# Four-layer graph network with graph, multi-head and edge-typed attention

A Trainium2 kernel in raw Bass, and a series of changes to it. Each change is traced through the code, then its result is given.

The kernel takes graphs two at a time, in `SLOTS` = 2 slots over `B // SLOTS` rounds, and sends each through four layers: graph attention, multi-head attention, edge-typed attention and graph attention again, each on normalised features with a residual. With D = 256 and N = 512, each of the eight PSUM banks holds one [128, 512] fp32 tile, and `place` deals the fills of a round over three rings of banks. `pe` fills the banks, `act` and `dve` read them, `pool` clamps the adjacency and finishes the scale and shift of the normalisation, and `sp` moves data to and from memory. Each bank has a `filled` and an `emptied` semaphore that rise through all rounds, and a wait compares them with the round number times the fills per round plus the fill's place in the round. The named signals between engines count in the same way.

## The inputs

The reference program's inputs, by name, type and shape:

~~~text
x: float32 [32, 512, 256]
adj: int32 [32, 512, 512]
L0_gnn_W: float32 [256, 256]
L0_gnn_a: float32 [512]
L1_gnn_Wq: float32 [256, 256]
L1_gnn_bq: float32 [256]
L1_gnn_Wk: float32 [256, 256]
L1_gnn_bk: float32 [256]
L1_gnn_Wv: float32 [256, 256]
L1_gnn_bv: float32 [256]
L1_gnn_Wo: float32 [256, 256]
L1_gnn_bo: float32 [256]
L2_gnn_a0: float32 [256]
L2_gnn_a1: float32 [256]
L2_gnn_a2: float32 [256]
L2_gnn_a3: float32 [256]
L3_gnn_W: float32 [256, 256]
L3_gnn_a: float32 [1, 512]
~~~

## The kernel

This version passes the check below. Parts that the changes do not touch are left out, as marked.

~~~python
from contextlib import ExitStack
import concourse.bass as bass
from concourse import mybir
P = 128
SLOTS = 2
F32 = mybir.dt.float32
F16 = mybir.dt.float16
BF16 = mybir.dt.bfloat16
I16 = mybir.dt.int16
I32 = mybir.dt.int32
ALU = mybir.AluOpType
ACT = mybir.ActivationFunctionType
AX = mybir.AxisListType.X
MAX = bass.bass_isa.ReduceOp.max
EPS = 1e-5
SLOPE = 0.2
EDGE_FILL = -9e15
MASKED = -1e30
LOWEST = -3e38
EDGE_TYPES = 4
LAYERS = 4
GAT = (0, 3)
class Signal:
    def __init__(self, nc, ctx, name, per_round):
        self.sem = ctx.enter_context(nc.semaphore(name))
        self.per_round = per_round
    def wait(self, engine, rnd, k):
        engine.wait_ge(self.sem, rnd * self.per_round + k)
    def wait_second(self, engine, rnd, k, sem, value):
        second_wait(engine, sem, value, self.sem, rnd * self.per_round + k)
def second_wait(engine, sem, value, round_sem, round_value):
    if not isinstance(round_value, int):
        round_value = engine.to_reg(round_value)
    engine.wait_ge(sem, value)
    engine.wait_ge(round_sem, round_value)
class Bank:
    def __init__(self, nc, ctx, index, tensor):
        self.tensor = tensor
        self.filled = ctx.enter_context(nc.semaphore(f"bank{index}_filled"))
        self.emptied = ctx.enter_context(nc.semaphore(f"bank{index}_emptied"))
        self.per_round = 0
def gnn_stack_kernel(nc, x, adj, W0, a0_vec, Wq, bq, Wk, bk, Wv, bv, Wo, bo,
                     e0, e1, e2, e3, W3, a3_vec, out):
    B, N, D = x.shape
    H = 8
    HD = D // H
    NT = N // P
    DC = D // P
    ROUNDS = B // SLOTS
    HPG = P // HD
    GROUPS = H // HPG
    ITEMS = SLOTS * H
    QK_SCALE = float(HD) ** -0.5
# ... lines 54 to 57 left out
    with ExitStack() as ctx:
        def sb(name, shape, dt):
            return ctx.enter_context(nc.sbuf_tensor(name, shape, dt))
        def sem(name):
            return ctx.enter_context(nc.semaphore(name))
# ... lines 63 to 114 left out
        def flat32(t, s):
            return t[:, s].rearrange("p h n -> p (h n)").bitcast(F32)
# ... lines 117 to 122 left out
        banks = [Bank(nc, ctx, i, ctx.enter_context(nc.psum_tensor(f"bank{i}", [P, N], F32)))
                 for i in range(8)]
        RINGS = {"product": (0, 1, 2), "turned": (3, 4, 5), "mixed": (6, 7)}
        def attention_order():
            for i in range(ITEMS + 2):
                for t in range(NT):
                    if i < ITEMS:
                        yield "scores", i, t
                    if i >= 2:
                        yield "turn", i - 2, t
                if i >= 2 and (i - 2) % HPG == HPG - 1:
                    yield "mix", (i - 2) // HPG, 0
                if i >= 2 and (i - 2) % H == H - 1:
                    yield "project", (i - 2) // H, 0
# ... lines 137 to 177 left out
                            yield "turned", ("eprobs", s, j)
                    for s in slots:
                        for t in range(NT):
                            yield "mixed", ("emix", s, t)
        place, used = {}, {name: 0 for name in RINGS}
        for name, key in fills():
            bank = banks[RINGS[name][used[name] % len(RINGS[name])]]
            used[name] += 1
            place[key] = (bank, bank.per_round)
            bank.per_round += 1
        def await_empty(pe, rnd, key):
            bank, nth = place[key]
            pe.wait_ge(bank.emptied, rnd * bank.per_round + nth)
            return bank.tensor
        def await_filled(engine, rnd, key):
            bank, nth = place[key]
            engine.wait_ge(bank.filled, rnd * bank.per_round + nth + 1)
            return bank.tensor
        def await_chain_and_filled(engine, rnd, key, links):
            bank, nth = place[key]
            second_wait(engine, dve_chain, links, bank.filled, rnd * bank.per_round + nth + 1)
            return bank.tensor
        def await_read(engine, rnd, keys):
            last = {}
            for key in keys:
                bank, nth = place[key]
                last[id(bank)] = bank, nth
            for bank, nth in last.values():
                engine.wait_ge(bank.emptied, rnd * bank.per_round + nth + 1)
        def filled(key):
            return place[key][0].filled
        def emptied(key):
            return place[key][0].emptied
        def hT_keys(l, s):
            return [("hT", l, s, k) for k in range(DC)]
        consts_in = sem("consts_in")
        consts_made = sem("consts_made")
        consts_chain = sem("consts_chain")
        setup_filled = sem("setup_filled")
        setup_emptied = sem("setup_emptied")
        setup_done = sem("setup_done")
# ... lines 219 to 233 left out
        STACKED = 2 * GROUPS * HPG * 4 * 16
# ... lines 235 to 247 left out
        CONST_DMAS = 5 + 1 + 4 + 2 + 2 * GROUPS + EDGE_TYPES * DC
        block = ctx.enter_context(nc.Block())
        @block.sync
        def _(sp):
            def const(dst, src):
                sp.dma_start(dst, src).then_inc(consts_in, 16)
            def row(v, lo_, size):
                return v[lo_:lo_ + size].rearrange("(o d) -> o d", o=1).partition_broadcast(P).squeeze(1)
            for k, w in enumerate((Wq, Wk, Wv, Wo, W3)):
                const(ring[:, k // 2, 2 * (k % 2)].rearrange("p (c d) -> p c d", c=DC),
                      w.rearrange("(c p) d -> p c d", p=P))
            const(w0[:, :, :], W0.rearrange("(c p) e -> p c e", p=P))
            const(src_bc[:, 0], row(a0_vec, 0, D))
            const(dst_bc[:, 0], row(a0_vec, D, D))
            const(src_bc[:, 1], row(a3_vec, 0, D))
            const(dst_bc[:, 1], row(a3_vec, D, D))
            const(bv_bc[:, :], row(bv, 0, D))
            const(bo_bc[:, :], row(bo, 0, D))
            for f, b in enumerate((bq, bk)):
                for gr in range(GROUPS):
                    const(qk_bias[:, f * GROUPS + gr:f * GROUPS + gr + 1],
                          b[gr * P:(gr + 1) * P].rearrange("(p o) -> p o", o=1))
            for c, a in enumerate((e0, e1, e2, e3)):
                for k in range(DC):
                    const(edge_a[:, c, k:k + 1], a[k * P:(k + 1) * P].rearrange("(p o) -> p o", o=1))
            for s in slots:
                sp.dma_start(xs[:, s], x_nodes[s]).then_inc(x_in[s].sem, 16)
                sp.dma_start(adj_in[:, s], adj_rows[s]).then_inc(adj_in_sem[s].sem, 16)
            def one_round(rnd, last):
                for s in slots:
                    for f in range(2 * GROUPS):
                        split_ready.wait(sp, rnd, s * 2 * GROUPS + f + 1)
                        keys, gr = divmod(f, GROUPS)
                        stack = (qs, ks)[keys]
                        for quarter, part in enumerate(((hi, lo, hi, lo), (hi, hi, lo, lo))[keys]):
                            for hh in range(HPG):
                                sp.dma_start(stack[HD * quarter:HD * (quarter + 1), s, gr * HPG + hh],
                                             part[HD * hh:HD * (hh + 1), s, f]).then_inc(stacked[s].sem, 16)
                if not last:
                    for s in slots:
                        adj_ready.wait(sp, rnd, s + 1)
                        sp.dma_start(adj_in[:, s], adj_rows[rnd * SLOTS + (SLOTS + s)]).then_inc(adj_in_sem[s].sem, 16)
                for s in slots:
                    await_read(sp, rnd, [("gat", LAYERS - 1, s, t) for t in range(NT)])
                    sp.dma_start(out_nodes[rnd * SLOTS + s], hs[:, s]).then_inc(stored[s].sem, 16)
                    if not last:
                        sp.dma_start(xs[:, s], x_nodes[rnd * SLOTS + (SLOTS + s)]).then_inc(x_in[s].sem, 16)
            if ROUNDS > 1:
                with sp.Fori(0, ROUNDS - 1) as rnd:
                    one_round(rnd, False)
            one_round(ROUNDS - 1, True)
            for s in slots:
                stored[s].wait(sp, ROUNDS - 1, 16)
        @block.gpsimd
        def _(pool):
            nc.gpsimd.memset(ident[:, :], 0.0).then_inc(consts_chain, 1)
            nc.gpsimd.memset(identb[:, :], 0.0).then_inc(consts_chain, 1)
            nc.gpsimd.memset(ones[:, :], 1.0).then_inc(consts_made, 1)
            nc.gpsimd.memset(minus_half[:, :], -0.5).then_inc(consts_made, 1)
            for s in slots:
                nc.gpsimd.memset(wh[:, s, :, D:D + 1], 1.0).then_inc(consts_made, 1)
            pool.wait_ge(consts_chain, 2)
            for m in (ident, identb):
                nc.gpsimd.affine_select(out=m[:, :], in_=m[:, :], compare_op=ALU.not_equal, fill=1.0, base=0,
                                        pattern=[[-1, P]], channel_multiplier=1).then_inc(consts_made, 1)
            pool.wait_ge(setup_done, 2)
            def clamp_adjacency(rnd):
                for s in slots:
                    adj_in_sem[s].wait_second(pool, rnd, 16, consts_chain, 2)
                    adj_used.wait_second(pool, rnd, s + 1, consts_chain, 2)
                    nc.gpsimd.tensor_scalar(adjc[:, s].rearrange("p t n -> p (t n)"),
                                            adj_in[:, s].rearrange("p t n -> p (t n)"),
                                            5.0, -1.0, ALU.min, ALU.max).then_inc(adj_ready.sem, 1)
            def normalise(rnd, l, s):
                nonlocal links
                var_ready.wait(pool, rnd, l * SLOTS + s + 1)
                nc.gpsimd.tensor_tensor(rstd[:, s], veps[:, s], minus_half[:, :], ALU.pow).then_inc(pool_chain, 1)
                links += 1
                pool.wait_ge(pool_chain, links)
                nc.gpsimd.tensor_tensor(shift[:, s], negm[:, s], rstd[:, s], ALU.mult).then_inc(norm_ready.sem, 1)
            def one_round(rnd, last):
                nonlocal links
                links = 0
                pool.sem_clear(pool_chain)
                for l in range(LAYERS):
                    for s in slots:
                        normalise(rnd, l, s)
                    if l in GAT:
                        for s in slots:
                            k = GAT.index(l) * SLOTS + s
                            gm_ready.wait_second(pool, rnd, k + 1, consts_chain, 2)
                            nc.gpsimd.partition_all_reduce(gmax[:, s], gm[:, s], P, MAX).then_inc(gmax_ready.sem, 1)
                    if l == 1:
                        for s in slots:
                            h_ready.wait(pool, rnd, l * SLOTS + s + 1)
                            nc.gpsimd.tensor_tensor(xs[:, s], xs[:, s], bo_bc[:, :].unsqueeze(1).to_broadcast([P, NT, D]),
                                                    ALU.add).then_inc(bo_added.sem, 1)
                        for s in slots:
                            bank, nth = place[("scores", s * H + H - 1, NT - 1)]
                            second_wait(pool, consts_chain, 2, bank.filled, rnd * bank.per_round + nth + 1)
                            nc.gpsimd.memset(edge[s], EDGE_FILL).then_inc(edge_cleared.sem, 1)
                if not last:
                    clamp_adjacency(rnd + 1)
            links = 0
            pool.sem_inc(adj_used.sem, SLOTS)
            clamp_adjacency(0)
            if ROUNDS > 1:
                with pool.Fori(0, ROUNDS - 1) as rnd:
                    one_round(rnd, False)
            one_round(ROUNDS - 1, True)
        @block.scalar
        def _(act):
            act.wait_ge(consts_in, CONST_DMAS * 16)
            nc.scalar.mul(qk_bias[:, 0:GROUPS], qk_bias[:, 0:GROUPS], QK_SCALE).then_inc(setup_done, 1)
            act.wait_ge(setup_done, 2)
            def copy_out(rnd, key, dst, src=lambda bank: bank[:, :]):
                bank = await_filled(act, rnd, key)
                nc.scalar.copy(dst, src(bank)).then_inc(emptied(key), 1)
            def features(rnd, l, s):
                norm_ready.wait(act, rnd, l * SLOTS + s + 1)
                if l == 0:
                    stored[s].wait(act, rnd, 0)
                for t in range(NT):
                    last = nc.scalar.activation(hs[:, s, t], xs[:, s, t], ACT.Relu, bias=shift[:, s, t:t + 1],
                                                scale=rstd[:, s, t:t + 1])
                last.then_inc(h_ready.sem, 1)
            def gat(rnd, l):
                gi = GAT.index(l)
                for s in slots:
                    for j in range(NT // 2):
                        copy_out(rnd, ("wh", l, s, j), wh[:, s, 2 * j:2 * j + 2, 0:D],
                                 lambda bank: bank[:, :].rearrange("p (a d) -> p a d", a=2))
                for s in slots:
                    await_read(act, rnd, [("f", l, s)])
                    nc.scalar.activation(bcol[:, s], g[:, s], ACT.Exp, bias=ngmax[:, s, 0:1])
                    nc.scalar.activation(dcol[:, s], g[:, s], ACT.Exp, bias=ngmax[:, s, 1:2], scale=SLOPE)
                    nc.scalar.activation(z_hi[s], z_hi[s], ACT.Exp, scale=SLOPE - 1.0)
                    nc.scalar.activation(z_lo[s], z_lo[s], ACT.Exp, scale=1.0 - SLOPE).then_inc(rows_ready.sem, 1)
                    rows_ready.wait(act, rnd, gi * SLOTS + s + 1)
                    for j in range(NT):
                        nc.scalar.activation(pT[:, s, j], z_lo[s], ACT.Copy,
                                             scale=bcol[:, s, j:j + 1]).then_inc(outer_ready.sem, 1)
                if l == 0:
                    for s in slots:
                        await_read(act, rnd, [("gat", l, s, t) for t in range(NT)])
                        nc.scalar.activation(elu_exp[s], elu_exp[s], ACT.Exp).then_inc(elu_out.sem, 1)
            def attention(rnd):
                for s in slots:
                    for f in range(2 * GROUPS):
                        key = ("qk", s, f)
                        bank = await_filled(act, rnd, key)
                        if s * 2 * GROUPS + f >= 2:
                            split_ready.wait(act, rnd, s * 2 * GROUPS + f - 1)
                        nc.scalar.activation(qf[:, f % 2], bank[:, :], ACT.Identity, bias=qk_bias[:, f:f + 1],
                                             scale=QK_SCALE if f < GROUPS else 1.0).then_inc(emptied(key), 1)
                for i in range(ITEMS + 2):
                    for t in range(NT):
                        if 1 <= i < ITEMS + 1:
                            s, h = divmod(i - 1, H)
                            if t == 0:
                                scores_ready.wait(act, rnd, i)
                            last = nc.scalar.activation(ring[:, (i - 1) % 3, t], ring[:, (i - 1) % 3, t], ACT.Exp,
                                                        bias=negmax[:, s, h, t:t + 1], accum_out=den[:, s, t, h:h + 1])
                            if t == NT - 1:
                                last.then_inc(probs_ready.sem, 1)
                        if i >= 2 and t % 2 == 1:
                            if (i - 2) // HPG:
                                await_filled(act, rnd, ("heads", (i - 2) // HPG - 1))
                            copy_out(rnd, ("probs", i - 2, t), pT[:, (i - 2) % HPG, t])
                    if i >= 2 and (i - 2) % HPG == HPG - 1:
                        s, gr = divmod((i - 2) // HPG, GROUPS)
                        copy_out(rnd, ("heads", s * GROUPS + gr), hT[:, s, gr])
            def edges(rnd):
                for c in range(EDGE_TYPES):
                    for s in slots:
                        if c == 0:
                            await_read(act, rnd, hT_keys(2, s))
                        if c >= 2:
                            await_filled(act, rnd, ("edge", c - 2, s, NT - 1))
                        for k in range(DC):
                            last = nc.scalar.activation(ha[s][:, c % 2, k], hT[:, s, k], ACT.Copy,
                                                        scale=edge_a[:, c, k:k + 1])
                        last.then_inc(ha_ready.sem, 1)
                for s in slots:
                    edge_ready.wait(act, rnd, s + 1)
                    for t in range(NT):
                        last = nc.scalar.activation(edge[s][:, t], edge[s][:, t], ACT.Exp, bias=edge_neg[:, s, t:t + 1],
                                                    accum_out=edge_den[:, s, t:t + 1])
                    last.then_inc(edge_probs.sem, 1)
                for s in slots:
                    for j in range(1, NT, 2):
                        copy_out(rnd, ("eprobs", s, j), pT[:, s, j])
            with act.Fori(0, ROUNDS) as rnd:
                for s in slots:
                    for j in range(NT // 2):
                        copy_out(rnd, ("adj", s, j), adjT[:, s, 2 * j:2 * j + 2],
                                 lambda bank: bank[:, :].bitcast(BF16).rearrange("p (a n) -> p a n", a=2))
                for l in range(LAYERS):
                    for s in slots:
                        features(rnd, l, s)
                    for s in slots:
                        copy_out(rnd, ("hT", l, s, 1), hT[:, s, 1])
                    if l in GAT:
                        gat(rnd, l)
                    if l == 1:
# ... lines 453 to 456 left out
        def _(dve):
            links = 0
            def link(instruction):
                nonlocal links
                links += 1
                instruction.then_inc(dve_chain, 1)
                dve.wait_ge(dve_chain, links)
            raw = [ring[:, k // 2, 2 * (k % 2)].rearrange("p (c d) -> p c d", c=DC) for k in range(5)]
            dve.wait_ge(consts_in, CONST_DMAS * 16)
            dve.wait_ge(consts_made, 4 + SLOTS)
            for k, dst in enumerate((wqT, wkT, wvT, woT, w3T)):
                for c in range(DC):
                    n = k * DC + c
                    dve.wait_ge(setup_filled, n + 1)
                    nc.vector.tensor_copy(dst[:, c], banks[n % 2].tensor[:, 0:D]).then_inc(setup_emptied, 1)
            dve.wait_ge(setup_emptied, 5 * DC)
            junk = hT[:, 0].rearrange("p k (a d) -> p (k a) d", a=2)
# ... lines 474 to 483 left out
            def statistics(rnd, l, s):
                if l == 0:
                    x_in[s].wait(dve, rnd, 16)
                for t in range(NT):
                    last = nc.vector.bn_stats(stats[:, s, t], xs[:, s, t])
                link(last)
                for t in range(NT):
                    last = nc.vector.bn_aggr(mv[:, s, t], stats[:, s, t])
                link(last)
                nc.vector.tensor_scalar(negm[:, s], mv[:, s, :, 0], -1.0, None, ALU.mult)
                nc.vector.tensor_scalar(veps[:, s], mv[:, s, :, 1], EPS, None, ALU.add).then_inc(var_ready.sem, 1)
            def gat(rnd, l):
# ... lines 496 to 527 left out
                for s in slots:
                    gat_residual(rnd, l, s)
                    if l == 0:
                        elu_out.wait(dve, rnd, s + 1)
                        link(nc.vector.tensor_tensor(xs[:, s], xs[:, s], elu_exp[s], ALU.add))
                        statistics(rnd, 1, s)
            def gat_residual(rnd, l, s):
                for t in range(NT):
                    key = ("gat", l, s, t)
                    bank = await_filled(dve, rnd, key)
                    link(nc.vector.reciprocal(rcp[:, s, t:t + 1], bank[:, D:D + 1]))
                    if l == 0:
                        nc.vector.tensor_scalar(elu_pos[s][:, t], bank[:, 0:D], rcp[:, s, t:t + 1], 0.0, ALU.mult, ALU.max)
                        nc.vector.tensor_scalar(elu_exp[s][:, t], bank[:, 0:D], rcp[:, s, t:t + 1], 0.0, ALU.mult,
                                                ALU.min).then_inc(emptied(key), 1)
                    else:
                        nc.vector.scalar_tensor_tensor(out=hs[:, s, t], in0=bank[:, 0:D], scalar=rcp[:, s, t:t + 1],
                                                       in1=xs[:, s, t], op0=ALU.mult, op1=ALU.add).then_inc(emptied(key), 1)
                if l == 0:
                    await_read(dve, rnd, [("gat", l, s, t) for t in range(NT)])
                    link(nc.vector.scalar_tensor_tensor(out=xs[:, s], in0=elu_pos[s], scalar=-1.0, in1=xs[:, s],
                                                        op0=ALU.add, op1=ALU.add))
            def attention(rnd):
                for s in slots:
                    adj_ready.wait(dve, rnd, s + 1)
                    link(nc.vector.tensor_scalar(mask[:, s], adjc[:, s], 0.0, MASKED, ALU.is_equal, ALU.mult))
                    for f in range(2 * GROUPS):
# ... lines 555 to 558 left out
                    for j in range(NT // 2):
                        key = ("v", s, j)
                        bank = await_filled(dve, rnd, key)
                        nc.vector.tensor_tensor(wh[:, s, 2 * j:2 * j + 2, 0:D],
                                                bank[:, :].rearrange("p (a d) -> p a d", a=2),
                                                bv_bc[:, :].unsqueeze(1).to_broadcast([P, 2, D]),
                                                ALU.add).then_inc(emptied(key), 1)
                masks_made = links
                for i in range(ITEMS + 2):
                    for t in range(NT):
                        if i < ITEMS:
                            s, h = divmod(i, H)
                            if t == 0 and i >= 3:
                                await_chain_and_filled(dve, rnd, ("probs", i - 3, NT - 1), masks_made)
                            key = ("scores", i, t)
                            bank = await_chain_and_filled(dve, rnd, key, masks_made)
                            last = nc.vector.tensor_tensor_reduce(out=ring[:, i % 3, t], in0=bank[:, :],
                                                                  in1=mask[:, s, t], scale=1.0, scalar=LOWEST,
                                                                  op0=ALU.add, op1=ALU.max,
                                                                  accum_out=rowmax[:, s, t, h:h + 1])
                            last.then_inc(emptied(key), 1)
                        if i >= 2 and t % 2 == 0:
                            if (i - 2) // HPG:
                                await_filled(dve, rnd, ("heads", (i - 2) // HPG - 1))
                            key = ("probs", i - 2, t)
                            bank = await_filled(dve, rnd, key)
                            nc.vector.tensor_copy(pT[:, (i - 2) % HPG, t], bank[:, :]).then_inc(emptied(key), 1)
                    if i < ITEMS:
                        await_read(dve, rnd, [("scores", i, t) for t in range(NT)])
                        nc.vector.tensor_scalar(negmax[:, s, h], rowmax[:, s, :, h], -1.0, None,
                                                ALU.mult).then_inc(scores_ready.sem, 1)
                    if i >= 2 and (i - 2) % H == H - 1:
                        project(rnd, (i - 2) // H)
            def project(rnd, s):
                probs_ready.wait(dve, rnd, (s + 1) * H)
                link(nc.vector.scalar_tensor_tensor(out=den[:, s], in0=rowmax[:, s], scalar=MASKED / 2, in1=den[:, s],
                                                    op0=ALU.is_ge, op1=ALU.mult))
# ... lines 596 to 598 left out
                for gr in range(GROUPS):
                    await_read(dve, rnd, [("heads", s * GROUPS + gr)])
                    key = ("rden", s, gr)
                    bank = await_filled(dve, rnd, key)
                    nc.vector.tensor_tensor(hT[:, s, gr], hT[:, s, gr], bank[:, :], ALU.mult).then_inc(emptied(key), 1)
                bo_added.wait(dve, rnd, s + 1)
                for j in range(NT // 2):
                    key = ("wo", s, j)
                    bank = await_filled(dve, rnd, key)
                    nc.vector.tensor_tensor(xs[:, s, 2 * j:2 * j + 2], xs[:, s, 2 * j:2 * j + 2],
                                            bank[:, :].rearrange("p (a d) -> p a d", a=2), ALU.add).then_inc(emptied(key), 1)
                await_read(dve, rnd, [("wo", s, j) for j in range(NT // 2)])
                statistics(rnd, 2, s)
            def edges(rnd):
                for c in range(EDGE_TYPES):
                    for s in slots:
                        link(nc.vector.tensor_scalar(mask[:, s].bitcast(I16), adjc[:, s], float(c + 1), None, ALU.is_equal))
                        if c == EDGE_TYPES - 1:
                            dve.sem_inc(adj_used.sem, 1)
                        if c == 0:
                            edge_cleared.wait(dve, rnd, s + 1)
                        for t in range(NT):
                            key = ("edge", c, s, t)
                            bank = await_chain_and_filled(dve, rnd, key, links)
                            nc.vector.copy_predicated(edge[s][:, t], mask[:, s, t].bitcast(I16),
                                                      bank[:, :]).then_inc(emptied(key), 1)
                for s in slots:
                    await_read(dve, rnd, [("edge", EDGE_TYPES - 1, s, t) for t in range(NT)])
                    link(nc.vector.reduce_max(edge_max[:, s], edge[s], AX))
                    link(nc.vector.scalar_tensor_tensor(out=edge_neg[:, s], in0=edge_max[:, s], scalar=SLOPE,
                                                        in1=edge_max[:, s], op0=ALU.mult, op1=ALU.max))
                    link(nc.vector.tensor_scalar(edge_neg[:, s], edge_neg[:, s], -1.0, None, ALU.mult))
                    nc.vector.scalar_tensor_tensor(out=edge[s], in0=edge[s], scalar=SLOPE, in1=edge[s],
                                                   op0=ALU.mult, op1=ALU.max).then_inc(edge_ready.sem, 1)
                for s in slots:
                    for j in range(0, NT, 2):
                        key = ("eprobs", s, j)
                        bank = await_filled(dve, rnd, key)
                        nc.vector.tensor_copy(pT[:, s, j], bank[:, :]).then_inc(emptied(key), 1)
                for s in slots:
                    edge_probs.wait(dve, rnd, s + 1)
                    link(nc.vector.reciprocal(rcp[:, s], edge_den[:, s]))
                    for t in range(NT):
                        key = ("emix", s, t)
                        bank = await_filled(dve, rnd, key)
                        nc.vector.scalar_tensor_tensor(out=xs[:, s, t], in0=bank[:, 0:D], scalar=rcp[:, s, t:t + 1],
                                                       in1=xs[:, s, t], op0=ALU.mult, op1=ALU.add).then_inc(emptied(key), 1)
                    await_read(dve, rnd, [("emix", s, t) for t in range(NT)])
                    statistics(rnd, 3, s)
            with dve.Fori(0, ROUNDS) as rnd:
# ... lines 649 to 652 left out
                for l in range(LAYERS):
                    for s in slots:
                        key = ("hT", l, s, 0)
                        bank = await_filled(dve, rnd, key)
                        nc.vector.tensor_copy(hT[:, s, 0], bank[:, :]).then_inc(emptied(key), 1)
                    if l in GAT:
                        gat(rnd, l)
# ... lines 660 to 664 left out
        def _(pe):
            pe.wait_ge(consts_in, CONST_DMAS * 16)
            pe.wait_ge(consts_made, 4 + SLOTS)
            raw = [ring[:, k // 2, 2 * (k % 2)].rearrange("p (c d) -> p c d", c=DC) for k in range(5)]
            for k in range(5):
# ... lines 670 to 678 left out
            def turn(rnd, key, src):
                bank = await_empty(pe, rnd, key)
                for t in range(NT):
                    last = nc.tensor.transpose(bank[:, t * P:(t + 1) * P], src(t), ident[:, :])
                last.then_inc(filled(key), 1)
            def product(rnd, key, width, terms):
                bank = await_empty(pe, rnd, key)
                for a, sums in enumerate(terms):
                    for n, (lhsT, rhs) in enumerate(sums):
                        last = nc.tensor.matmul(bank[:, a * width:(a + 1) * width], lhsT, rhs,
                                                start=(n == 0), stop=(n == len(sums) - 1))
                last.then_inc(filled(key), 1)
            def project_nodes(rnd, key, s, j, w):
                product(rnd, key, D, [[(hT[:, s, k, t * P:(t + 1) * P], w[:, k]) for k in range(DC)]
                                      for t in (2 * j, 2 * j + 1)])
            def gat(rnd, l):
                gi = GAT.index(l)
                for s in slots:
                    await_read(pe, rnd, hT_keys(l, s))
                    product(rnd, ("f", l, s), N, [[(f_rep[:, gi, k], hT[:, s, k]) for k in range(DC)]])
                    for j in range(NT // 2):
                        project_nodes(rnd, ("wh", l, s, j), s, j, (w0, w3T)[gi])
                for s in slots:
                    gat_probs.wait(pe, rnd, gi * SLOTS + s + 1)
                    for t in range(NT):
                        product(rnd, ("gat", l, s, t), D + 1,
                                [[(pT[:, s, j, t * P:(t + 1) * P], wh[:, s, j]) for j in range(NT)]])
            def attention(rnd):
# ... lines 707 to 713 left out
                for what, i, t in attention_order():
                    if what == "scores":
                        s, h = divmod(i, H)
                        if h == 0 and t == 0:
                            stacked[s].wait(pe, rnd, STACKED)
                        product(rnd, ("scores", i, t), N, [[(qs[:, s, h, t * P:(t + 1) * P], ks[:, s, h])]])
                    if what == "turn":
                        if t == 0:
                            probs_ready.wait(pe, rnd, i + 1)
                        turn(rnd, ("probs", i, t), lambda q: ring[:, i % 3, q, t * P:(t + 1) * P])
                    if what == "mix":
                        s, gr = divmod(i, GROUPS)
                        key = ("heads", i)
                        bank = await_empty(pe, rnd, key)
                        await_read(pe, rnd, [("probs", i * HPG + hh, q) for hh in range(HPG) for q in range(NT)])
                        if gr == 0:
                            await_read(pe, rnd, [("v", s, j) for j in range(NT // 2)])
                        for q in range(NT):
                            for hh in range(HPG):
                                e = (gr * HPG + hh) * HD
                                last = nc.tensor.matmul(bank[hh * HD:(hh + 1) * HD, :], wh[:, s, q, e:e + HD], pT[:, hh, q],
                                                        start=(q == 0), stop=(q == NT - 1))
                        last.then_inc(filled(key), 1)
                    if what == "project":
                        rden_ready.wait(pe, rnd, i + 1)
                        for k in range(GROUPS):
                            turn(rnd, ("rden", i, k), lambda q: hs[:, i, q, k * P:(k + 1) * P])
                        await_read(pe, rnd, [("rden", i, k) for k in range(GROUPS)])
                        for j in range(NT // 2):
                            project_nodes(rnd, ("wo", i, j), i, j, woT)
            def edges(rnd):
                for c in range(EDGE_TYPES):
                    for s in slots:
                        if c == 0:
                            await_read(pe, rnd, hT_keys(2, s))
                        ha_ready.wait(pe, rnd, c * SLOTS + s + 1)
                        for t in range(NT):
                            product(rnd, ("edge", c, s, t), N,
                                    [[(ha[s][:, c % 2, k, t * P:(t + 1) * P], hT[:, s, k]) for k in range(DC)]])
                for s in slots:
                    edge_probs.wait(pe, rnd, s + 1)
                    for j in range(NT):
                        turn(rnd, ("eprobs", s, j), lambda q: edge[s][:, q, j * P:(j + 1) * P])
                for s in slots:
                    await_read(pe, rnd, [("eprobs", s, j) for j in range(NT)])
                    for t in range(NT):
                        product(rnd, ("emix", s, t), D,
                                [[(pT[:, s, j, t * P:(t + 1) * P], hs[:, s, j]) for j in range(NT)]])
            with pe.Fori(0, ROUNDS) as rnd:
                for s in slots:
                    adj_ready.wait(pe, rnd, s + 1)
                    for j in range(NT // 2):
                        key = ("adj", s, j)
                        bank = await_empty(pe, rnd, key)[:, :].bitcast(BF16)
                        for a in range(2):
                            for t in range(NT):
                                last = nc.tensor.transpose(bank[:, a * N + t * P:a * N + (t + 1) * P],
                                                           adjc[:, s, t, (2 * j + a) * P:(2 * j + a + 1) * P], identb[:, :])
                        last.then_inc(filled(key), 1)
                for l in range(LAYERS):
                    for s in slots:
                        h_ready.wait(pe, rnd, l * SLOTS + s + 1)
                        for k in range(DC):
                            turn(rnd, ("hT", l, s, k), lambda q: hs[:, s, q, k * P:(k + 1) * P])
# ... lines 778 to 783 left out
_INS = ["x", "adj", "L0_gnn_W", "L0_gnn_a", "L1_gnn_Wq", "L1_gnn_bq", "L1_gnn_Wk", "L1_gnn_bk", "L1_gnn_Wv", "L1_gnn_bv",
        "L1_gnn_Wo", "L1_gnn_bo", "L2_gnn_a0", "L2_gnn_a1", "L2_gnn_a2", "L2_gnn_a3", "L3_gnn_W", "L3_gnn_a"]
def kernel(**inputs):
# ... lines 787 to 791 left out
    for name in _INS:
# ... lines 793 to 796 left out
        args.append(nc.dram_tensor(f"in_{name}", a.shape, mybir.dt.from_np(a.dtype), kind="ExternalInput").ap())
    out = nc.dram_tensor("out", inputs["x"].shape, F32, kind="ExternalOutput").ap()
# ... lines 799 to 802 left out
~~~

## The check

Each version is built for the chip and then run in the instruction-level simulator with its race detector on. The run must end, and the outputs must be finite and agree with the reference within bounds. A version can fail by a data race (a PSUM bank conflict among them), a semaphore race, a deadlock, NaN or inf, wrong values, a read of memory that it has not written, or a refusal by the build. The simulator fills memory that was never written with NaN and refuses most reads of bytes that still belong to an earlier tile.

## Change 1, to the kernel above

~~~diff
--- before.py
+++ after.py
@@ -187,7 +187,7 @@
             bank.per_round += 1
         def await_empty(pe, rnd, key):
             bank, nth = place[key]
-            pe.wait_ge(bank.emptied, rnd * bank.per_round + nth)
+            pe.wait_ge(bank.emptied, rnd * bank.per_round + nth + 1)
             return bank.tensor
         def await_filled(engine, rnd, key):
             bank, nth = place[key]
@@ -203,7 +203,7 @@
                 bank, nth = place[key]
                 last[id(bank)] = bank, nth
             for bank, nth in last.values():
-                engine.wait_ge(bank.emptied, rnd * bank.per_round + nth + 1)
+                engine.wait_ge(bank.emptied, rnd * bank.per_round + nth + 2)
         def filled(key):
             return place[key][0].filled
         def emptied(key):
@@ -297,7 +297,7 @@
                     one_round(rnd, False)
             one_round(ROUNDS - 1, True)
             for s in slots:
-                stored[s].wait(sp, ROUNDS - 1, 16)
+                stored[s].wait(sp, ROUNDS - 1, 16 + 1)
         @block.gpsimd
         def _(pool):
             nc.gpsimd.memset(ident[:, :], 0.0).then_inc(consts_chain, 1)
@@ -366,7 +366,7 @@
             def features(rnd, l, s):
                 norm_ready.wait(act, rnd, l * SLOTS + s + 1)
                 if l == 0:
-                    stored[s].wait(act, rnd, 0)
+                    stored[s].wait(act, rnd, 1)
                 for t in range(NT):
                     last = nc.scalar.activation(hs[:, s, t], xs[:, s, t], ACT.Relu, bias=shift[:, s, t:t + 1],
                                                 scale=rstd[:, s, t:t + 1])
@@ -437,6 +437,8 @@
                 for s in slots:
                     for j in range(1, NT, 2):
                         copy_out(rnd, ("eprobs", s, j), pT[:, s, j])
+            for s in slots:
+                act.sem_inc(stored[s].sem, 1)
             with act.Fori(0, ROUNDS) as rnd:
                 for s in slots:
                     for j in range(NT // 2):
@@ -759,6 +761,8 @@
                     for t in range(NT):
                         product(rnd, ("emix", s, t), D,
                                 [[(pT[:, s, j, t * P:(t + 1) * P], hs[:, s, j]) for j in range(NT)]])
+            for bank in banks:
+                pe.sem_inc(bank.emptied, 1)
             with pe.Fori(0, ROUNDS) as rnd:
                 for s in slots:
                     adj_ready.wait(pe, rnd, s + 1)
~~~

Every bank's `emptied` and each `stored[s]` start one higher, and the thresholds in `await_empty`, `await_read`, `features` and the final `stored` wait rise by one. Two things are to be checked: whether every wait on an `emptied` semaphore counts the added one exactly once, and whether `stored[s]`, raised by both `act` and the stores, reaches each threshold only after the store it stands for.

`await_empty` and `await_read` are the two helpers that wait on `bank.emptied`, and `pe` adds one to each bank before its loop. Every fill adds one more when it is read. `await_empty` now needs `rnd * bank.per_round + nth + 1`, which is the added one plus the reads of all earlier fills. `await_read` needs `nth + 2`, which is the added one plus those reads and that of the named fill. The added one is counted exactly once in both, and the lowest threshold, 1, is supplied by `pe` itself.

`act` adds one to `stored[s]` before its loop, and each store adds 16. `features` in round `rnd` needs `rnd * 16 + 1`. The store of round `rnd` cannot be contributing yet, because `sp` first waits for the reads of `("gat", LAYERS - 1, s, t)`, three layers behind this call. So all 16 increments of every earlier store are needed. The final threshold is `(ROUNDS - 1) * 16 + 17`, the whole sum of `ROUNDS` stores and the added one. In round 0 the threshold is 1, already supplied by `act`.

Verdict: it passes the check.

Result: the version passed the check.

## Change 2, to the kernel above

~~~diff
--- before.py
+++ after.py
@@ -26,13 +26,6 @@
         self.per_round = per_round
     def wait(self, engine, rnd, k):
         engine.wait_ge(self.sem, rnd * self.per_round + k)
-    def wait_second(self, engine, rnd, k, sem, value):
-        second_wait(engine, sem, value, self.sem, rnd * self.per_round + k)
-def second_wait(engine, sem, value, round_sem, round_value):
-    if not isinstance(round_value, int):
-        round_value = engine.to_reg(round_value)
-    engine.wait_ge(sem, value)
-    engine.wait_ge(round_sem, round_value)
 class Bank:
     def __init__(self, nc, ctx, index, tensor):
         self.tensor = tensor
@@ -193,10 +186,6 @@
             bank, nth = place[key]
             engine.wait_ge(bank.filled, rnd * bank.per_round + nth + 1)
             return bank.tensor
-        def await_chain_and_filled(engine, rnd, key, links):
-            bank, nth = place[key]
-            second_wait(engine, dve_chain, links, bank.filled, rnd * bank.per_round + nth + 1)
-            return bank.tensor
         def await_read(engine, rnd, keys):
             last = {}
             for key in keys:
@@ -313,8 +302,8 @@
             pool.wait_ge(setup_done, 2)
             def clamp_adjacency(rnd):
                 for s in slots:
-                    adj_in_sem[s].wait_second(pool, rnd, 16, consts_chain, 2)
-                    adj_used.wait_second(pool, rnd, s + 1, consts_chain, 2)
+                    adj_in_sem[s].wait(pool, rnd, 16)
+                    adj_used.wait(pool, rnd, s + 1)
                     nc.gpsimd.tensor_scalar(adjc[:, s].rearrange("p t n -> p (t n)"),
                                             adj_in[:, s].rearrange("p t n -> p (t n)"),
                                             5.0, -1.0, ALU.min, ALU.max).then_inc(adj_ready.sem, 1)
@@ -335,7 +324,7 @@
                     if l in GAT:
                         for s in slots:
                             k = GAT.index(l) * SLOTS + s
-                            gm_ready.wait_second(pool, rnd, k + 1, consts_chain, 2)
+                            gm_ready.wait(pool, rnd, k + 1)
                             nc.gpsimd.partition_all_reduce(gmax[:, s], gm[:, s], P, MAX).then_inc(gmax_ready.sem, 1)
                     if l == 1:
                         for s in slots:
@@ -343,8 +332,7 @@
                             nc.gpsimd.tensor_tensor(xs[:, s], xs[:, s], bo_bc[:, :].unsqueeze(1).to_broadcast([P, NT, D]),
                                                     ALU.add).then_inc(bo_added.sem, 1)
                         for s in slots:
-                            bank, nth = place[("scores", s * H + H - 1, NT - 1)]
-                            second_wait(pool, consts_chain, 2, bank.filled, rnd * bank.per_round + nth + 1)
+                            await_filled(pool, rnd, ("scores", s * H + H - 1, NT - 1))
                             nc.gpsimd.memset(edge[s], EDGE_FILL).then_inc(edge_cleared.sem, 1)
                 if not last:
                     clamp_adjacency(rnd + 1)
@@ -568,10 +556,11 @@
                     for t in range(NT):
                         if i < ITEMS:
                             s, h = divmod(i, H)
+                            dve.wait_ge(dve_chain, masks_made)
                             if t == 0 and i >= 3:
-                                await_chain_and_filled(dve, rnd, ("probs", i - 3, NT - 1), masks_made)
+                                await_filled(dve, rnd, ("probs", i - 3, NT - 1))
                             key = ("scores", i, t)
-                            bank = await_chain_and_filled(dve, rnd, key, masks_made)
+                            bank = await_filled(dve, rnd, key)
                             last = nc.vector.tensor_tensor_reduce(out=ring[:, i % 3, t], in0=bank[:, :],
                                                                   in1=mask[:, s, t], scale=1.0, scalar=LOWEST,
                                                                   op0=ALU.add, op1=ALU.max,
@@ -619,7 +608,8 @@
                             edge_cleared.wait(dve, rnd, s + 1)
                         for t in range(NT):
                             key = ("edge", c, s, t)
-                            bank = await_chain_and_filled(dve, rnd, key, links)
+                            dve.wait_ge(dve_chain, links)
+                            bank = await_filled(dve, rnd, key)
                             nc.vector.copy_predicated(edge[s][:, t], mask[:, s, t].bitcast(I16),
                                                       bank[:, :]).then_inc(emptied(key), 1)
                 for s in slots:
~~~

The helpers that paired a chain wait with a round wait are removed; `pool` keeps only the round waits, and `dve` waits on `dve_chain` separately before `await_filled`. Two things are to be checked: whether `pool` has already met `consts_chain` at 2 wherever that wait is dropped, and whether round-dependent thresholds no longer passed through `to_reg` are still built and waited on correctly before each instruction.

`pool` raises `consts_chain` twice, with the memsets of `ident` and `identb`, and runs `pool.wait_ge(consts_chain, 2)` before `affine_select`, ahead of `clamp_adjacency(0)` and of the round loop. The semaphore that `one_round` clears is `pool_chain`, a different one. So at each place where the wait is dropped, `consts_chain` has already been seen at 2 on the same queue and has not fallen.

`Signal.wait` forms `rnd * self.per_round + k`, and `await_filled` forms `rnd * bank.per_round + nth + 1`; these are the expressions that the removed helpers passed on. `var_ready.wait(pool, rnd, l * SLOTS + s + 1)` already hands such an expression to `wait_ge`, where it is lowered to register operations. For an integer round `to_reg` was skipped anyway. On `dve`, `masks_made` and `links` are Python integers. `dve.wait_ge(dve_chain, ...)` and `await_filled` both stand on that queue ahead of `tensor_tensor_reduce` and `copy_predicated`, so each instruction still follows its mask and its filled bank.

Verdict: it passes the check.

Result: the version passed the check.

## Change 3, on top of change 1

~~~diff
--- before.py
+++ after.py
@@ -366,7 +366,7 @@
             def features(rnd, l, s):
                 norm_ready.wait(act, rnd, l * SLOTS + s + 1)
                 if l == 0:
-                    stored[s].wait(act, rnd, 1)
+                    stored[s].wait(act, rnd, 0)
                 for t in range(NT):
                     last = nc.scalar.activation(hs[:, s, t], xs[:, s, t], ACT.Relu, bias=shift[:, s, t:t + 1],
                                                 scale=rstd[:, s, t:t + 1])
~~~

In layer 0, `features` now waits for `stored[s]` at `rnd * 16` instead of `rnd * 16 + 1`, while `act` still adds one before the loop. Two things are to be checked: whether `stored[s]` reaches `rnd * 16` only after the previous round's store has finished reading `hs[:, s]`, and whether the `norm_ready` wait before it orders the writes of `hs[:, s]` after that store.

`act` adds one to `stored[s]` before its loop, and each store adds 16. When `features` starts round `rnd`, the earlier stores can contribute `rnd * 16` in all. A threshold of `rnd * 16` is therefore met with one of those increments missing, so the count alone does not show that the last store has finished reading `hs[:, s]`.

`norm_ready` is raised by `normalise` after `var_ready`, which `statistics` raises. For `l == 0`, `statistics` begins with `x_in[s].wait(dve, rnd, 16)`. After round 0 that wait covers the load into `xs[:, s]`, which `sp` issued directly behind the store on the same queue. Both transfers span 128 partitions and so use 16 engines. The Trainium skill's page "DMA: Bandwidth & Descriptors" says that when a later descriptor on one engine's queue completes, an earlier one has finished reading. The full count on `x_in[s]` shows this for all 16 engines, so the `norm_ready` wait keeps the writes of `hs[:, s]` behind the store's reads. Round 0 has no earlier store, and the final wait on `sp` still needs the whole sum.

Verdict: it passes the check.

Result: the version passed the check.
